# A change to a kernel

A Trainium2 kernel in Tile for eight cores. Each change is traced through the code before it is run; then its result is given, and at the end why.

## The inputs

From the reference program:

~~~python
kernel_name = 'mk_seq_preln_d2_jaxref_r8_324883'
~~~

The reference program's inputs, by name, type and shape, before any split over the cores:

~~~text
L0_attn_x: bfloat16 [2, 1024, 256]
L0_attn_W_attn: bfloat16 [256, 768]
L0_attn_W_proj: bfloat16 [256, 256]
L0_attn_lambda_q1: bfloat16 [256]
L0_attn_lambda_k1: bfloat16 [256]
L0_attn_lambda_q2: bfloat16 [256]
L0_attn_lambda_k2: bfloat16 [256]
L0_ffn_W_syn: bfloat16 [1024, 256]
L0_ffn_b_syn: bfloat16 [1024]
L0_ffn_W_out: bfloat16 [256, 1024]
L0_ffn_b_out: bfloat16 [256]
L0_ffn_gamma: bfloat16 [256]
L0_ffn_beta: bfloat16 [256]
L1_attn_Wq: bfloat16 [256, 2048]
L1_attn_Wk: bfloat16 [256, 2048]
L1_attn_Wv: bfloat16 [256, 2048]
L1_attn_Wo: bfloat16 [2048, 256]
L1_attn_bo: bfloat16 [256]
L1_ffn_w1: bfloat16 [256, 256]
L1_ffn_w3: bfloat16 [256, 256]
L1_ffn_w2: bfloat16 [256, 256]
L1_ffn_wr: bfloat16 [8, 256]
~~~

## The kernel

This version passes the check below.

~~~python
import ml_dtypes
import numpy as np
import concourse.bass as bass
import concourse.tile as tile
from concourse import mybir
BF = mybir.dt.bfloat16
F32 = mybir.dt.float32
ALU = mybir.AluOpType
ACT = mybir.ActivationFunctionType
AX = mybir.AxisListType
LAM_INIT = 0.2
EPS = 1e-5
AIM = 93.5
GAIN3 = 0.6
ZAIM = 1.33
DENS = 1024 * 0.1647
GROUP = [list(range(8))]
def input_shard_spec():
    return {"L0_attn_x": ("core_a", None, None)}
def _consts():
    ident = np.eye(128, dtype=np.float32)
    sel = np.zeros((2, 2, 2, 128, 128), np.float32)
    for p in range(2):
        for a in range(2):
            for g in range(2):
                for d in range(8):
                    qr = g * 64 + (2 * p + a) * 8 + d
                    kr = 32 + qr
                    e = 64 * a + g * 8 + d
                    sel[0, p, 0, qr, e] = 1
                    sel[0, p, 1, qr, e + 16] = 1
                    sel[0, p, 0, qr, e + 48] = 1
                    sel[1, p, 0, kr, e] = 1
                    sel[1, p, 0, kr, e + 16] = 1
                    sel[1, p, 1, kr, e + 48] = 1
    mats = [ident] + [sel[q, p, l] for q in range(2) for p in range(2) for l in range(2)]
    bfc = np.concatenate(mats, axis=1).astype(ml_dtypes.bfloat16)
    sc = 8 ** -0.5
    hs = np.zeros((64, 16, 128), np.float32)
    for e in range(128):
        for hp in range(16):
            hs[2 * hp + e // 64, hp, e] = 1
            hs[32 + 2 * hp + e // 64, hp, e] = 1
    hs = np.concatenate([hs[:, 0:8], hs[:, 8:16]], axis=0).reshape(128, 1024).astype(ml_dtypes.bfloat16)
    f = np.zeros((128, 3 + 128 + 17), np.float32)
    f[0:32, 0] = sc
    f[32:64, 0] = 1.0
    f[96:128, 0] = 1.0
    f[64:96, 1] = -sc
    for r in (32, 33, 96, 97):
        f[r, 2] = 1.0
    f[:, 3:131] = ident
    f[:, 131:148] = np.arange(17)
    bm = np.zeros((8, 128, 2), np.float32)
    for r in range(8):
        bm[r, :, r // 4] = 1.0 - LAM_INIT
    return bfc, f, bm, hs
def kernel(tc, ins, outs):
    nc = tc.nc
    out = outs[0]
    x = ins["L0_attn_x"]
    bfc_np, fc_np, bm_np, hs_np = _consts()
    hs_d = nc.inline_tensor(hs_np, name="hsel")
    bfc_d = nc.inline_tensor(bfc_np, name="bfc")
    fc_d = nc.inline_tensor(fc_np, name="fcc")
    bm_d = nc.inline_tensor(bm_np, name="bmask")
    PE, V, S, G = nc.tensor, nc.vector, nc.scalar, nc.gpsimd
    pid_v = nc.vector.partition_id()
    b4_v = nc.vector.snap((pid_v // 4) * 4)
    with tc.sbuf_pool(name="sb", bufs=1) as sb, tc.sbuf_pool(name="wk", bufs=2) as wk, \
            tc.psum_pool(name="ps", bufs=2) as ps:
        def ps_s(dt=F32, w=1024):
            return ps.tile([128, w], dt, name="s", tag="s", bufs=2)
        def ps_t(dt=F32, w=512):
            return ps.tile([128, w], dt, name="t", tag="t", bufs=3)
        def ps_o(dt=F32, w=512):
            return ps.tile([128, w], dt, name="o", tag="o", bufs=1)
        def ps_m(dt=F32, w=512):
            return ps.tile([128, w], dt, name="m", tag="t", bufs=3)
        ET = mybir.EngineType
        man = tc.manual_schedule(engines={ET.PE, ET.Activation, ET.DVE, ET.Pool, ET.SP})
        man.__enter__()
        S.preload_act_table_set("natural_log_exp_and_others")
        xb = sb.tile([128, 8, 256], BF, name="xb", tag="J4")
        idb = sb.tile([128, 128], BF, name="idb")
        for h in range(2):
            nc.sync.dma_start(out=xb[:, 4 * h:4 * h + 4, :],
                              in_=x[0, 512 * h:512 * h + 512, :].rearrange("(t p) e -> p t e", p=128))
            if h == 0:
                nc.sync.dma_start(out=idb[:], in_=bfc_d[:, 0:128])
        cb = sb.tile([128, bfc_np.shape[1]], BF, name="cb")
        fc = sb.tile([128, fc_np.shape[1]], F32, name="fc")
        lamv = sb.tile([128, 4, 2], BF, name="lamv")
        for i, n in enumerate(("q1", "k1", "q2", "k2")):
            G.dma_start(out=lamv[:, i, :], in_=ins["L0_attn_lambda_" + n].rearrange("(p c) -> p c", c=2))
        nc.sync.dma_start(out=fc[:], in_=fc_d[:])
        pid_a = nc.scalar.partition_id()
        j_a = nc.scalar.snap(pid_a % 4)
        wst = sb.tile([128, 2, 192], BF, name="wst")
        wa = ins["L0_attn_W_attn"].rearrange("(k p) n -> p k n", p=128)
        for k in range(2):
            nc.scalar.dma_start(out=wst[:, k, 0:128].rearrange("p (g c) -> p g c", g=4),
                                in_=wa[:, k, 0:512].rearrange("p (g c) -> p g c", g=4)[:, :, bass.ds(j_a * 32, 32)])
        nc.scalar.dma_start(out=wst[:, :, 128:192], in_=wa[:, :, bass.ds(j_a * 64 + 512, 64)])
        pid_s = nc.sync.partition_id()
        j_s = nc.sync.snap(pid_s % 4)
        nc.sync.dma_start(out=cb[:], in_=bfc_d[:])
        wsw = sb.tile([128, 4096], BF, name="wsw", tag="W8")
        wsyn = wsw[:, 0:2048].rearrange("p (t d) -> p t d", t=8)
        wout = wsw[:, 2048:4096].rearrange("p (t d) -> p t d", t=2)
        nc.sync.dma_start(out=wsyn, in_=ins["L0_ffn_W_syn"].rearrange("(t p) d -> p t d", p=128))
        nc.sync.dma_start(out=wout, in_=ins["L0_ffn_W_out"].rearrange("(t p) d -> p t d", p=128))
        bm = sb.tile([128, 2], F32, name="bm")
        nc.sync.dma_start(out=bm[:], in_=bm_d[bass.ds(pid_s, 1)].rearrange("o p c -> (o p) c"))
        xo = sb.tile([128, 2, 256], BF, name="xo")
        nc.sync.dma_start(out=xo[:], in_=x[0, bass.ds(j_s * 256, 256), :].rearrange("(t p) e -> p t e", p=128))
        wpj = sb.tile([128, 2, 256], BF, name="wpj")
        nc.sync.dma_start(out=wpj[:], in_=ins["L0_attn_W_proj"].rearrange("(k p) n -> p k n", p=128))
        bs8 = sb.tile([128, 8], BF, name="bs8")
        nc.sync.dma_start(out=bs8[:], in_=ins["L0_ffn_b_syn"].rearrange("(p c) -> p c", c=8))
        bsr = sb.tile([64, 1024], BF, name="bsr")
        G.memset(bsr[:], 0.0)
        for r in (0, 32):
            nc.sync.dma_start(out=bsr[r:r + 1, :], in_=ins["L0_ffn_b_syn"].rearrange("(o c) -> o c", o=1))
        w132 = sb.tile([128, 3, 2, 256], BF, name="w132")
        for i, n in enumerate(("w1", "w3", "w2")):
            nc.sync.dma_start(out=w132[:, i], in_=ins["L1_ffn_" + n].rearrange("(t p) d -> p t d", p=128))
        wr = sb.tile([8, 256], BF, name="wr")
        nc.sync.dma_start(out=wr[:], in_=ins["L1_ffn_wr"][:])
        vecs = sb.tile([128, 4, 256], BF, name="vecs")
        for i, n in enumerate(("L0_ffn_b_out", "L0_ffn_gamma", "L0_ffn_beta", "L1_attn_bo")):
            nc.sync.dma_start(out=vecs[:, i, :], in_=ins[n][:].partition_broadcast(128))
        wqkv = sb.tile([128, 3, 2, 2048], BF, name="wqkv")
        for i, n in enumerate(("Wk", "Wv", "Wq")):
            nc.sync.dma_start(out=wqkv[:, i], in_=ins["L1_attn_" + n].rearrange("(k p) n -> p k n", p=128))
        hsel = sb.tile([128, 1024], BF, name="hsel")
        nc.sync.dma_start(out=hsel[:], in_=hs_d[:])
        wo = sb.tile([128, 16, 256], BF, name="wo")
        nc.sync.dma_start(out=wo[:], in_=ins["L1_attn_Wo"].rearrange("(k p) n -> p k n", p=128))
        ident = idb[:]
        def sel(q, p, l):
            o = 128 * (1 + q * 4 + p * 2 + l)
            return cb[:, o:o + 128]
        identf = fc[:, 3:131]
        onesm = sb.tile([128, 128], BF, name="onesm")
        V.memset(onesm[:], 1.0 / 256)
        onesf = sb.tile([128, 128], F32, name="onesf")
        V.memset(onesf[:], 1.0)
        epst = sb.tile([128, 1], F32, name="epst")
        V.memset(epst[:], EPS)
        onesb5 = onesm[:].unsqueeze(1).to_broadcast([128, 4, 128])
        def busy(n):
            wp = ps_t()
            for i in range(n):
                PE.matmul(wp[:].rearrange("p (a b) -> p a b", a=4), onesm[:], onesb5, start=True, stop=True)
        busy(6)
        zt, qbz = [], []
        for i in range(2):
            z_ = sb.tile([128, 2, 2, 64], BF, name=f"ztile{i}")
            G.memset(z_[:], 0.0)
            zt.append(z_)
            b_ = sb.tile([128, 2, 128], BF, name=f"qbz{i}")
            qbz.append(b_)
        kvbd = [sb.tile([128, 8, 128], BF, name=f"kvbd{c}") for c in range(2)]
        ksb = sb.tile([128, 16, 2], BF, name="ksb")
        onesb = sb.tile([128, 1], BF, name="onesb")
        G.memset(onesb[:], 1.0)
        vaug = sb.tile([128, 8, 4, 17], BF, name="vaug")
        G.memset(vaug[:, :, :, 16:17], 1.0)
        xT = sb.tile([128, 2, 1024], BF, name="xT", tag="E4")
        st = sb.tile([128, 8, 6], F32, name="st")
        mv = sb.tile([128, 8, 2], F32, name="mv")
        r8 = sb.tile([128, 8], F32, name="r8")
        mps = ps_o()
        wc = sb.tile([128, 2, 192], F32, name="wc")
        whi = sb.tile([128, 2, 192], BF, name="whi")
        wlo = sb.tile([128, 2, 192], BF, name="wlo")
        tps = []
        for hf in range(2):
            tp = ps_t(BF, 1024)
            tps.append(tp)
            for t in range(4):
                for k in range(2):
                    PE.transpose(tp[:, (k * 4 + t) * 128:(k * 4 + t + 1) * 128],
                                 xb[:, 4 * hf + t, k * 128:(k + 1) * 128], ident)
        for k in range(2):
            PE.matmul(mps[:, 0:192], onesm[:], wst[:, k, :], start=k == 0, stop=k == 1)
        def stats(t):
            V.bn_stats(st[:, t, :], xb[:, t, :])
        def r_half(h):
            S.activation(r8[:, 4 * h:4 * h + 4], mv[:, 4 * h:4 * h + 4, 1], ACT.Ln, bias=epst[:])
            S.activation(r8[:, 4 * h:4 * h + 4], r8[:, 4 * h:4 * h + 4], ACT.Exp, scale=-0.5)
        def xT_half(h):
            S.copy(xT[:, :, h * 512:(h + 1) * 512], tps[h][:].rearrange("p (k q) -> p k q", k=2))
        lp = wk.tile([128, 2, 2], F32, name="lp")
        G.tensor_tensor(lp[:], lamv[:, 0:4:2, :], lamv[:, 1:4:2, :], ALU.mult)
        lr = wk.tile([128, 2], F32, name="lr")
        G.tensor_tensor(lr[:], lp[:, :, 0], lp[:, :, 1], ALU.add)
        lps = ps_t()
        PE.matmul(lps[:, 0:2], onesf[:], lr[:], start=True, stop=True)
        le = wk.tile([128, 2], F32, name="le")
        lam = wk.tile([128, 1], F32, name="lam")
        svec = sb.tile([128, 1], F32, name="svec")
        rbp = [ps_t() for h in range(2)]
        qk = [ps_s() for h in range(2)]
        def qk_mm(h):
            for n, (w, k) in enumerate(((whi, 0), (whi, 1), (wlo, 0), (wlo, 1))):
                PE.matmul(qk[h][:, 0:512], w[:, k, 0:128], xT[:, k, h * 512:(h + 1) * 512],
                          start=n == 0, stop=n == 3)
        def rb_mm(h):
            for t in range(4):
                PE.matmul(rbp[h][:, t * 128:(t + 1) * 128], r8[:, 4 * h + t:4 * h + t + 1].to_broadcast([128, 128]),
                          identf, start=True, stop=True)
        for t in range(4):
            stats(t)
        for t in range(4):
            V.bn_aggr(mv[:, t, :], st[:, t, :])
        xT_half(0)
        r_half(0)
        S.activation(le[:], lps[:, 0:2], ACT.Exp)
        G.tensor_tensor(lam[:], le[:, 0:1], le[:, 1:2], ALU.subtract)
        G.tensor_scalar(lam[:], lam[:], LAM_INIT, None, ALU.add)
        G.tensor_tensor(svec[:], fc[:, 1:2], lam[:], ALU.mult)
        G.tensor_tensor(svec[:], svec[:], fc[:, 0:1], ALU.add)
        for t in range(4, 7):
            stats(t)
        for k in range(2):
            V.tensor_tensor(wc[:, k, :], wst[:, k, :], mps[:, 0:192], ALU.subtract)
        V.tensor_copy(whi[:], wc[:])
        V.tensor_tensor(wlo[:], wc[:], whi[:], ALU.subtract)
        stats(7)
        for t in range(4, 8):
            V.bn_aggr(mv[:, t, :], st[:, t, :])
        rb_mm(0)
        qk_mm(0)
        rb = sb.tile([128, 1024], F32, name="rb", tag="B4")
        qkf = sb.tile([128, 1024], F32, name="qkf", tag="C4")
        qhi = sb.tile([128, 1024], BF, name="qhi", tag="Q2a")
        qlo = sb.tile([128, 1024], BF, name="qlo", tag="Q2b")
        def hs(h):
            return slice(h * 512, (h + 1) * 512)
        xT_half(1)
        S.activation(rb[:, hs(0)], rbp[0][:], ACT.Copy, scale=svec[:])
        V.tensor_tensor(qkf[:, hs(0)], qk[0][:, 0:512], rb[:, hs(0)], ALU.mult)
        r_half(1)
        S.copy(qhi[:, hs(0)], qkf[:, hs(0)])
        qk_mm(1)
        V.tensor_tensor(qlo[:, hs(0)], qkf[:, hs(0)], qhi[:, hs(0)], ALU.subtract)
        rb_mm(1)
        S.activation(rb[:, hs(1)], rbp[1][:], ACT.Copy, scale=svec[:])
        qa = [sb.tile([128, 1024], BF, name=f"qa{p}") for p in range(2)]
        ka = [sb.tile([128, 1024], BF, name=f"ka{p}") for p in range(2)]
        def expand(which, p, h, eng):
            dst = (qa, ka)[which][p]
            hs = slice(h * 512, (h + 1) * 512)
            e = ps_t()
            PE.matmul(e[:], sel(which, p, 0), qhi[:, hs], start=True, stop=False)
            PE.matmul(e[:], sel(which, p, 1), qlo[:, hs], start=False, stop=True)
            if eng is V:
                V.tensor_scalar(dst[:, hs], e[:], fc[:, 2:3] if which == 1 else 0.0, None, ALU.add)
            elif which == 1:
                S.activation(dst[:, hs], e[:], ACT.Identity, bias=fc[:, 2:3])
            else:
                S.copy(dst[:, hs], e[:])
        def v_proj():
            vps = ps_t()
            for t in range(8):
                for k in range(2):
                    PE.matmul(vps[:, t * 64:(t + 1) * 64], xT[:, k, t * 128:(t + 1) * 128], whi[:, k, 128:192],
                              start=k == 0, stop=k == 1)
            V.tensor_tensor(vaug[:, :, :, 0:16], vps[:].rearrange("p (t h d) -> p t h d", t=8, h=4),
                            r8[:].unsqueeze(2).unsqueeze(3).to_broadcast([128, 8, 4, 16]), ALU.mult)
        absum = sb.tile([128, 2], F32, name="absum")
        junk = sb.tile([128, 2048], BF, name="junk", tag="J4")
        sca = sb.tile([128, 2], F32, name="sca")
        thr = sb.tile([128, 2], F32, name="thr")
        nthr = sb.tile([128, 2], F32, name="nthr")
        tern = sb.tile([128, 4096], BF, name="tern", tag="T8")
        tsyn = tern[:, 0:2048]
        tout = tern[:, 2048:4096]
        ta = sb.tile([128, 2048], BF, name="ta", tag="D4")
        tb = sb.tile([128, 2048], BF, name="tb", tag="C4")
        def scales_a():
            S.activation(junk[:], wsw[:, 0:2048], ACT.Abs, accum_out=absum[:, 0:1])
            S.activation(junk[:], wsw[:, 2048:4096], ACT.Abs, accum_out=absum[:, 1:2])
        def scales_b():
            aps = ps_o()
            PE.matmul(aps[:, 0:2], onesf[:], absum[:], start=True, stop=True)
            asb = wk.tile([128, 2], F32, name="asb")
            S.copy(asb[:], aps[:, 0:2])
            G.tensor_scalar(sca[:], asb[:], 1.0 / (1024 * 256), None, ALU.mult)
            G.tensor_scalar(thr[:], sca[:], 1e-8, 0.5, ALU.add, ALU.mult)
            G.tensor_scalar(nthr[:], thr[:], -1.0, None, ALU.mult)
            G.tensor_scalar(rs1[:], sca[:, 0:1], 1e-30, None, ALU.max)
        def ternary(c, lo, hi, eng):
            sl = slice(c * 2048 + lo, c * 2048 + hi)
            eng.tensor_scalar(ta[:, lo:hi], wsw[:, sl], thr[:, c:c + 1], None, ALU.is_gt)
            eng.tensor_scalar(tb[:, lo:hi], wsw[:, sl], nthr[:, c:c + 1], None, ALU.is_lt)
            eng.tensor_tensor(tern[:, sl], ta[:, lo:hi], tb[:, lo:hi], ALU.subtract)
        tsT = sb.tile([128, 2, 1024], BF, name="tsT", tag="E4")
        toT = sb.tile([128, 8, 256], BF, name="toT")
        def tern_T(c, q, tp):
            for i in range(4 * q, 4 * q + 4):
                if c == 0:
                    k, t = i // 8, i % 8
                    src = tsyn[:, t * 256 + k * 128:t * 256 + (k + 1) * 128]
                else:
                    n, t = i // 2, i % 2
                    src = tout[:, t * 1024 + n * 128:t * 1024 + (n + 1) * 128]
                o = (i * 128) % tp.shape[1]
                PE.transpose(tp[:, o:o + 128], src, ident)
        fst = sb.tile([128, 3], F32, name="fst")
        jk8 = sb.tile([128, 8], F32, name="jk8")
        bsc = sb.tile([64, 1024], F32, name="bsc", tag="B4")
        bhl = sb.tile([64, 1024], BF, name="bhl")
        ones1 = sb.tile([64, 128], BF, name="ones1")
        rs1 = sb.tile([128, 1], F32, name="rs1")
        t0 = sb.tile([128, 1], F32, name="t0")
        sig = sb.tile([128, 1], F32, name="sig0")
        base0 = sb.tile([128, 1], F32, name="base0")
        astep = sb.tile([128, 2], F32, name="astep")
        dstep3 = sb.tile([128, 1], F32, name="dstep3")
        dstep = sb.tile([128, 1], F32, name="dstep")
        def stats_a():
            V.reciprocal(rs1[:], rs1[:])
            G.memset(ones1[:], 1.0)
            V.tensor_scalar(jk8[:], bs8[:], rs1[:], 0.0, ALU.mult, ALU.add, accum_out=fst[:, 1:2])
            V.scalar_tensor_tensor(jk8[:], jk8[:], 1.0, jk8[:], ALU.mult, ALU.mult, accum_out=fst[:, 2:3])
        def bias_ops():
            hv = (slice(0, 512), slice(512, 1024))
            for h in hv:
                yield lambda: G.tensor_scalar(bsc[:, h], bsr[:, h], rs1[0:64, :], None, ALU.mult)
            yield lambda: G.tensor_copy(bhl[:], bsc[:])
            for h in hv:
                yield lambda: G.tensor_tensor(bhl[32:33, h], bsc[32:33, h], bhl[32:33, h], ALU.subtract)
        def stats_b(sp):
            f3 = sb.tile([128, 3], F32, name="f3")
            V.tensor_scalar(f3[:], sp[:, 0:3], 1.0 / 1024, None, ALU.mult)
            nv = sb.tile([128, 1], F32, name="nv")
            V.scalar_tensor_tensor(nv[:], f3[:, 1:2], f3[:, 1:2], f3[:, 2:3], ALU.mult, ALU.subtract)
            V.tensor_tensor(nv[:], f3[:, 0:1], nv[:], ALU.subtract)
            V.tensor_scalar(nv[:], nv[:], 1e-20, None, ALU.max)
            S.activation(sig[:], nv[:], ACT.Ln)
            S.activation(sig[:], sig[:], ACT.Exp, scale=0.5)
            return f3
        def stats_c(f3):
            V.scalar_tensor_tensor(t0[:], sig[:], ZAIM, f3[:, 1:2], ALU.mult, ALU.add)
            V.scalar_tensor_tensor(base0[:], sig[:], ZAIM - AIM / DENS, f3[:, 1:2], ALU.mult, ALU.add)
            V.tensor_scalar(dstep[:], sig[:], 1.0 / DENS, None, ALU.mult)
            V.tensor_scalar(dstep3[:], sig[:], GAIN3 / DENS, None, ALU.mult)
            V.tensor_scalar(astep[:, 0:1], sig[:], AIM / DENS, None, ALU.mult)
            V.tensor_scalar(astep[:, 1:2], sig[:], GAIN3 * AIM / DENS, None, ALU.mult)
        send = sb.tile([128, 8, 128], BF, name="send")
        recv = sb.tile([128, 8, 128], BF, name="recv")
        mxs, ops, pts = {}, {}, {}
        def s_tile(n):
            u, p, h = n // 4, (n // 2) % 2, n % 2
            if u == 0:
                p, h = h, p
            if n % 4 == 0:
                mxs[u] = wk.tile([128, 2, 2, 2], F32, name="mx", tag="mx", bufs=3)
            tl = ps_s()
            for a in range(2):
                PE.matmul(tl[:, a * 512:(a + 1) * 512], qa[p][64 * a:64 * a + 64, u * 128:(u + 1) * 128],
                          ka[p][64 * a:64 * a + 64, h * 512:(h + 1) * 512], start=True, stop=True)
            V.tensor_reduce(mxs[u][:, p, :, h], tl[:].rearrange("p (a k) -> p a k", a=2), AX.X, ALU.max, negate=True)
        def z_ops(u, pp_=slice(0, 2)):
            z_ = zt[u % 2]
            mx = mxs[u]
            mm = wk.tile([128, 2, 2], F32, name="mm", tag="mm")
            V.tensor_tensor(mm[:, pp_], mx[:, pp_, :, 0], mx[:, pp_, :, 1], ALU.min)
            G.tensor_copy(z_[:, pp_, :, 32], mm[:, pp_])
            G.tensor_tensor(z_[:, pp_, :, 33], mm[:, pp_], z_[:, pp_, :, 32], ALU.subtract)
        def z_mm(u, ps_=(0, 1)):
            z_ = zt[u % 2]
            us = slice(u * 128, (u + 1) * 128)
            m = ps_m()
            for p in ps_:
                ms = slice(p * 128, (p + 1) * 128)
                PE.matmul(m[:, ms], sel(0, p, 0), qhi[:, us], start=True, stop=False)
                PE.matmul(m[:, ms], sel(0, p, 1), qlo[:, us], start=False, stop=False)
                PE.matmul(m[:, ms], z_[:, p].rearrange("p a c -> p (a c)"), ident, start=False, stop=True)
            n = len(ps_)
            S.copy(qbz[u % 2][:, ps_[0]:ps_[0] + n, :],
                   m[:, ps_[0] * 128:(ps_[0] + n) * 128].rearrange("p (b q) -> p b q", b=n))
        def st_pair(i):
            u, p, c = i // 8, (i // 4) % 2, (i // 2) % 2
            wide = i >= 52
            if wide:
                w = ps_s()
                tl = [w[:, 0:512], w[:, 512:1024]]
            else:
                tl = [ps_t()[:], ps_t()[:]]
            for kk in range(4):
                kt = 4 * c + kk
                for a in range(2):
                    r_ = slice(64 * a, 64 * a + 64)
                    PE.matmul(tl[a][:, kk * 128:(kk + 1) * 128], ka[p][r_, kt * 128:(kt + 1) * 128],
                              qbz[u % 2][r_, p, :], start=True, stop=True)
            if wide:
                pt = wk.tile([128, 1024], BF, name="ptw", tag="ptw", bufs=2)
                S.activation(pt[:], w[:], ACT.Exp)
                for a in range(2):
                    pts[i + a] = pt[:, a * 512:(a + 1) * 512]
            else:
                for a in range(2):
                    pt = wk.tile([128, 512], BF, name="pt", tag="pt", bufs=4)
                    S.activation(pt[:], tl[a], ACT.Exp)
                    pts[i + a] = pt[:]
        def pv(i):
            u, p, c, a = i // 8, (i // 4) % 2, (i // 2) % 2, i % 2
            h = 2 * p + a
            if i % 8 == 0:
                ops[u] = ps_o()
            for kk in range(4):
                PE.matmul(ops[u][:, h * 17:(h + 1) * 17], pts[i][:, kk * 128:(kk + 1) * 128],
                          vaug[:, 4 * c + kk, h, :], start=(i % 8 == 0 and kk == 0),
                          stop=(i % 8 == 7 and kk == 3), skip_group_check=True)
        osbs = {}
        def finish_a(u):
            osbs[u] = wk.tile([128, 4, 17], F32, name="osb", tag="osb")
            S.copy(osbs[u][:].rearrange("p h d -> p (h d)"), ops[u][:, 0:68])
        def finish_b(u):
            osb = osbs[u]
            E_ = V if u == 7 else G
            rcm = wk.tile([128, 2, 4], F32, name="rcm")
            rc = wk.tile([128, 4], F32, name="rc")
            V.reciprocal(rc[:], osb[:, :, 16])
            E_.tensor_tensor(rcm[:], bm[:].unsqueeze(2).to_broadcast([128, 2, 4]),
                            rc[:].unsqueeze(1).to_broadcast([128, 2, 4]), ALU.mult)
            s, c = u // 2, (u % 2) * 64
            for b in range(2):
                E_.tensor_tensor(send[:, 4 * b + s, c:c + 64].rearrange("p (h d) -> p h d", h=4), osb[:, :, 0:16],
                                rcm[:, b, :].unsqueeze(2).to_broadcast([128, 4, 16]), ALU.mult)
        fin = []
        expand(0, 0, 0, S)
        expand(1, 0, 0, V)
        V.tensor_tensor(qkf[:, hs(1)], qk[1][:, 0:512], rb[:, hs(1)], ALU.mult)
        expand(0, 1, 0, S)
        expand(1, 1, 0, S)
        S.copy(qhi[:, hs(1)], qkf[:, hs(1)])
        bops = bias_ops()
        zp = None
        for n in range(32 + 7):
            if n < 32:
                s_tile(n)
                if n == 29:
                    z_ops(7, slice(0, 1))
                elif n == 31:
                    z_ops(7, slice(1, 2))
                elif n % 4 == 3:
                    z_ops(n // 4)
            if n == 0:
                V.tensor_tensor(qlo[:, hs(1)], qkf[:, hs(1)], qhi[:, hs(1)], ALU.subtract)
            if n == 1:
                expand(1, 0, 1, S)
                expand(1, 1, 1, S)
            if n == 2:
                scales_a()
            if n == 3:
                v_proj()
            if n == 4:
                expand(0, 0, 1, S)
                expand(0, 1, 1, S)
            for u in fin:
                finish_b(u)
            fin = []
            if n == 32:
                z_mm(7, (0,))
            if n == 33:
                z_mm(7, (1,))
            if 31 <= n < 35:
                busy(2)
            g = n - 6
            if 0 <= g < 32:
                st_pair(2 * g)
            if 1 <= g < 33:
                for i in (2 * g - 2, 2 * g - 1):
                    pv(i)
                    if i % 8 == 7:
                        finish_a(i // 8)
                        fin.append(i // 8)
            if n % 4 == 1 and 5 <= n < 33:
                z_mm((n - 5) // 4)
            if n == 5:
                scales_b()
            if n == 7:
                stats_a()
            if n in (8, 9, 12, 13, 16):
                next(bops)()
            if n in (17, 20, 24):
                k = (17, 20, 24).index(n)
                ternary(0, k * 256, k * 256 + 256, G)
            if n == 28:
                G.memset(ksb[:], 0.0)
            if n == 32:
                ternary(0, 768, 2048, V)
                ternary(1, 0, 2048, V)
                tsp = []
            if 34 <= n < 38:
                if n % 2 == 0:
                    tsp.append(ps_t(BF, 1024))
                tern_T(0, n - 34, tsp[-1])
                if n % 2 == 1:
                    k = len(tsp) - 1
                    V.tensor_copy(tsT[:, k, :], tsp[k][:])
        for u in fin:
            finish_b(u)
        zp = [ps_s()]
        S.activation(junk[:], tsyn, ACT.Abs, accum_out=fst[:, 0:1])
        zp.append(ps_s())
        def bias_mm(t):
            for h in range(2):
                PE.matmul(zp[t][:, h * 512:(h + 1) * 512], ones1[:], bhl[:, h * 512:(h + 1) * 512],
                          start=True, stop=False, skip_group_check=True)
        bias_mm(0)
        toTf = toT[:].rearrange("p a b -> p (a b)")
        for h in range(2):
            tp = ps_t(BF, 1024)
            for q in range(2):
                tern_T(1, 2 * h + q, tp)
            V.tensor_copy(toTf[:, h * 1024:(h + 1) * 1024], tp[:])
        bias_mm(1)
        with tc.collective(replica_groups=GROUP, shared_outs=[recv[:]], sems=1) as cc:
            (rs,) = cc.sems
            inc = cc.remote_dma_broadcast_einops(recv[:], send[:], remote_sem=rs, rearrange="R P S F -> S P R F")
            cc.wait_inc(rs, inc, acquire=[recv[:]])
        G.memset(kvbd[0][:], 0.0)
        G.memset(kvbd[1][:], 0.0)
        def rstd(r, var):
            S.activation(r, var, ACT.Ln, bias=epst[:])
            S.activation(r, r, ACT.Exp, scale=-0.5)
        def transp(dst, src, eng=None):
            tp = ps_t(BF, 1024)
            for k in range(2):
                for t in range(2):
                    PE.transpose(tp[:, (k * 2 + t) * 128:(k * 2 + t + 1) * 128], src[:, t, k * 128:(k + 1) * 128],
                                 ident)
            (eng or V.tensor_copy)(dst[:].rearrange("p a b -> p (a b)"), tp[:, 0:512])
        attT = sb.tile([128, 2, 256], BF, name="attT")
        x1 = sb.tile([128, 2, 256], F32, name="x1")
        xf = sb.tile([128, 2, 256], F32, name="xf")
        xfb = sb.tile([128, 2, 256], BF, name="xfb")
        xfT = sb.tile([128, 2, 256], BF, name="xfT")
        s6 = sb.tile([128, 2, 6], F32, name="s6")
        m2 = sb.tile([128, 2, 2], F32, name="m2")
        r2 = sb.tile([128, 2], F32, name="r2")
        att = sb.tile([128, 2, 256], BF, name="att")
        for t in range(2):
            V.tensor_tensor(att[:, t, :].rearrange("p (j c) -> p j c", j=4), recv[:, 0:4, t * 64:(t + 1) * 64],
                            recv[:, 4:8, t * 64:(t + 1) * 64], ALU.add)
            tp = ps_t(BF, 1024)
            for k in range(2):
                PE.transpose(tp[:, k * 128:(k + 1) * 128], att[:, t, k * 128:(k + 1) * 128], ident)
            (V.tensor_copy if t == 1 else S.copy)(attT[:, :, t * 128:(t + 1) * 128],
                                                  tp[:, 0:256].rearrange("p (k q) -> p k q", k=2))
        pps = []
        for t in range(2):
            pp = ps_t()
            pps.append(pp)
            for k in range(2):
                PE.matmul(pp[:, 0:256], attT[:, k, t * 128:(t + 1) * 128], wpj[:, k, :], start=k == 0, stop=k == 1)
        busy(5)
        def x1_a(t):
            V.bn_stats(s6[:, t, :], x1[:, t, :])
            V.bn_aggr(m2[:, t, :], s6[:, t, :])
            rstd(r2[:, t:t + 1], m2[:, t, 1:2])
        def x1_b(t):
            V.tensor_scalar(xfb[:, t, :], x1[:, t, :], m2[:, t, 0:1], r2[:, t:t + 1], ALU.subtract, ALU.mult)
            tp = ps_t(BF, 1024)
            for k in range(2):
                PE.transpose(tp[:, k * 128:(k + 1) * 128], xfb[:, t, k * 128:(k + 1) * 128], ident)
            (V.tensor_copy if t == 1 else S.copy)(xfT[:, :, t * 128:(t + 1) * 128],
                                                  tp[:, 0:256].rearrange("p (k q) -> p k q", k=2))
        for t in range(2):
            V.tensor_tensor(x1[:, t, :], pps[t][:, 0:256], xo[:, t, :], ALU.add)
            if t == 0:
                x1_a(0)
        def z_mm2(t):
            for h in range(2):
                for k in range(2):
                    PE.matmul(zp[t][:, h * 512:(h + 1) * 512], xfT[:, k, t * 128:(t + 1) * 128],
                              tsT[:, k, h * 512:(h + 1) * 512], start=False, stop=k == 1, skip_group_check=True)
        x1_b(0)
        x1_a(1)
        z_mm2(0)
        x1_b(1)
        z_mm2(1)
        sp = ps_o()
        PE.matmul(sp[:, 0:3], onesf[:], fst[:], start=True, stop=True)
        f3 = stats_b(sp)
        for t in range(2):
            G.tensor_scalar(xf[:, t, :], x1[:, t, :], m2[:, t, 0:1], r2[:, t:t + 1], ALU.subtract, ALU.mult)
        G.tensor_tensor(xf[:], xf[:], vecs[:, 0, :].unsqueeze(1).to_broadcast([128, 2, 256]), ALU.add)
        stats_c(f3)
        zs = sb.tile([128, 2, 1024], F32, name="zs", tag="Q8")
        jv = sb.tile([128, 1024], BF, name="jv", tag="Q2a")
        js = sb.tile([128, 1024], BF, name="js", tag="Q2b")
        zm = sb.tile([128, 2, 1024], F32, name="zm", tag="A8")
        cand = sb.tile([128, 2, 72], F32, name="cand")
        m17 = sb.tile([128, 2, 17], F32, name="m17")
        cn = sb.tile([128, 2, 4], F32, name="cn")
        tt = sb.tile([128, 2, 3], F32, name="tt")
        ntt = sb.tile([128, 2, 3], F32, name="ntt")
        dd = sb.tile([128, 2, 3], F32, name="dd")
        thz = sb.tile([128, 2], F32, name="thz")
        zb = sb.tile([128, 2, 1024], BF, name="zb", tag="D4")
        S.copy(zb[:, 0, :], zp[0][:])
        S.copy(zb[:, 1, :], zp[1][:])
        for t in range(2):
            S.copy(zs[:, t, :], zp[t][:])
        def count(t, n, thr_):
            V.tensor_scalar(jv[:], zb[:, t, :], thr_, None, ALU.is_ge, ALU.add, accum_out=cn[:, t, n:n + 1])
        def step(t, n):
            base = base0[:] if n == 0 else dd[:, t, n - 1:n]
            V.tensor_scalar(tt[:, t, n:n + 1], cn[:, t, n:n + 1], dstep3[:] if n == 2 else dstep[:], base,
                            ALU.mult, ALU.add)
            if n < 2:
                V.tensor_scalar(dd[:, t, n:n + 1], tt[:, t, n:n + 1], astep[:, n:n + 1], None, ALU.subtract)
        hid = sb.tile([128, 2, 1024], BF, name="hid", tag="B4")
        hT = sb.tile([128, 8, 256], BF, name="hT", tag="C4")
        def segmax(t, g):
            V.max(cand[:, t, g * 8:(g + 1) * 8], zm[:, t, g * 128:(g + 1) * 128])
        def mask(t):
            if t == 1:
                G.tensor_tensor(zm[:, t, :], js[:], zs[:, t, :], ALU.mult)
                return
            V.scalar_tensor_tensor(zm[:, t, :], zs[:, t, :], tt[:, t, 2:3], zs[:, t, :], ALU.is_lt, ALU.mult)
        def exact(t):
            S.activation(js[:], zp[t][:], ACT.Sign, bias=tt[:, t, 2:3], scale=-1.0, accum_out=cn[:, t, 3:4])
        def pick_ops(t):
            yield lambda: V.max(m17[:, t, 1:9], cand[:, t, 0:64])
            yield lambda: V.tensor_scalar(dd[:, t, 2:3], cn[:, t, 3:4], 0.5, 102.0 - 512.0, ALU.mult, ALU.add)
            yield lambda: V.match_replace(zm[:, t, 0:64], m17[:, t, 1:9], cand[:, t, 0:64], 0.0)
            yield lambda: V.max(m17[:, t, 9:17], zm[:, t, 0:64])
            yield lambda: V.scalar_tensor_tensor(cand[:, t, 0:17], fc[:, 131:148], dd[:, t, 2:3], m17[:, t, :],
                                                 ALU.is_equal, ALU.mult, accum_out=thz[:, t:t + 1])
            yield lambda: V.tensor_scalar(thz[:, t:t + 1], thz[:, t:t + 1], 0.0, None, ALU.max)
        yps = {}
        def hid_T(t):
            yps[t] = ps_o() if t == 0 else ps_m()
            for h in range(2):
                tp = ps_s(BF, 2048)
                for n in range(4):
                    c = (4 * h + n) * 128
                    PE.transpose(tp[:, n * 128:(n + 1) * 128], hid[:, t, c:c + 128], ident)
                S.copy(hT[:, 4 * h:4 * h + 4, t * 128:(t + 1) * 128],
                       tp[:, 0:512].rearrange("p (n q) -> p n q", n=4))
            for n in range(8):
                PE.matmul(yps[t][:, 0:256], hT[:, n, t * 128:(t + 1) * 128], toT[:, n, :], start=n == 0, stop=n == 7)
        def make_hid(t):
            V.scalar_tensor_tensor(hid[:, t, :], zs[:, t, :], thz[:, t:t + 1], zs[:, t, :], ALU.is_ge, ALU.mult)
        x2 = sb.tile([128, 2, 256], F32, name="x2")
        hb = sb.tile([128, 2, 256], BF, name="hb")
        sc2 = sb.tile([128, 1], F32, name="sc2")
        G.tensor_tensor(sc2[:], sca[:, 0:1], sca[:, 1:2], ALU.mult)
        G.tensor_tensor(x1[:], x1[:], vecs[:, 2, :].unsqueeze(1).to_broadcast([128, 2, 256]), ALU.add)
        ys = [wk.tile([128, 256], F32, name="y", tag="y") for t in range(2)]
        def ln_stats(t, src):
            V.bn_stats(s6[:, t, :], src)
            V.bn_aggr(m2[:, t, :], s6[:, t, :])
            rstd(r2[:, t:t + 1], m2[:, t, 1:2])
        def y_a(t):
            V.scalar_tensor_tensor(ys[t][:], yps[t][:, 0:256], sc2[:], xf[:, t, :], ALU.mult, ALU.add)
            ln_stats(t, ys[t][:])
            V.scalar_tensor_tensor(ys[t][:], ys[t][:], m2[:, t, 0:1], vecs[:, 1, :], ALU.subtract, ALU.mult)
        def y_b(t):
            V.scalar_tensor_tensor(x2[:, t, :], ys[t][:], r2[:, t:t + 1], x1[:, t, :], ALU.mult, ALU.add)
            ln_stats(t, x2[:, t, :])
        def y_c(t):
            V.tensor_scalar(hb[:, t, :], x2[:, t, :], m2[:, t, 0:1], r2[:, t:t + 1], ALU.subtract, ALU.mult)
        def cnt(t, n):
            count(t, n, t0[:] if n == 0 else tt[:, t, n - 1:n])
        w132T = sb.tile([128, 3, 2, 256], BF, name="w132T")
        wrT = sb.tile([128, 2, 8], BF, name="wrT")
        def w_T(i):
            tp = ps_t(BF, 1024)
            for k in range(2):
                for t in range(2):
                    PE.transpose(tp[:, (k * 2 + t) * 128:(k * 2 + t + 1) * 128],
                                 w132[:, i, t, k * 128:(k + 1) * 128], ident)
            if i == 0:
                for k in range(2):
                    PE.transpose(tp[:, 512 + k * 8:512 + (k + 1) * 8], wr[:, k * 128:(k + 1) * 128], ident[0:8, 0:8])
                S.copy(wrT[:].rearrange("p a b -> p (a b)"), tp[:, 512:528])
            S.activation(w132T[:, i].rearrange("p a b -> p (a b)"), tp[:, 0:512], ACT.Copy,
                         scale=1.0 if i == 0 else 0.5)
        cnt(0, 0)
        step(0, 0)
        cnt(0, 1)
        cnt(1, 0)
        step(0, 1)
        step(1, 0)
        cnt(0, 2)
        cnt(1, 1)
        step(0, 2)
        exact(0)
        step(1, 1)
        mask(0)
        cnt(1, 2)
        segmax(0, 0)
        step(1, 2)
        exact(1)
        for i in range(3):
            w_T(i)
        mask(1)
        for g in range(1, 8):
            segmax(0, g)
        for t in range(2):
            V.tensor_copy(m17[:, t, 0:1], tt[:, t, 2:3])
        for op in pick_ops(0):
            op()
        make_hid(0)
        hid_T(0)
        for g in range(8):
            segmax(1, g)
        for op in pick_ops(1):
            op()
        make_hid(1)
        y_a(0)
        hid_T(1)
        y_b(0)
        y_c(0)
        busy(14)
        y_a(1)
        y_b(1)
        y_c(1)
        hbT = sb.tile([128, 2, 256], BF, name="hbT")
        transp(hbT, hb)
        man.__exit__(None, None, None)
        man = tc.manual_schedule(engines={ET.PE, ET.Activation, ET.DVE})
        man.__enter__()
        kn = sb.tile([128, 2, 2048], BF, name="kn", tag="T8")
        vn = sb.tile([128, 2, 2048], BF, name="vn", tag="W8")
        qT = sb.tile([128, 16, 256], BF, name="qT", tag="Q8")
        def evac(dst, src, eng, relu):
            if eng is V:
                (V.tensor_scalar(dst, src, 0.0, None, ALU.max) if relu else V.tensor_copy(dst, src))
            else:
                S.activation(dst, src, ACT.Relu if relu else ACT.Copy)
        def unit(mode, fill, dst, relu):
            if mode == "t":
                for h in range(2):
                    tl = ps_t()
                    fill(h, tl[:])
                    evac(dst[:, h * 512:(h + 1) * 512], tl[:], V if h == 0 else S, relu)
            else:
                tl = ps_s()
                for h in range(2):
                    fill(h, tl[:, h * 512:(h + 1) * 512])
                evac(dst, tl[:], V if mode == "V" else S, relu)
        def proj(i, t, c, mode):
            def fill(h, o):
                cs = c * 1024 + h * 512
                for k in range(2):
                    PE.matmul(o, hbT[:, k, t * 128:(t + 1) * 128], wqkv[:, i, k, cs:cs + 512],
                              start=k == 0, stop=k == 1)
            unit(mode, fill, (kn, vn)[i][:, t, c * 1024:(c + 1) * 1024], i == 0)
        def qproj(g, mode):
            def fill(h, o):
                for i in range(2):
                    f = g * 4 + 2 * h + i
                    for k in range(2):
                        PE.matmul(o[:, i * 256:(i + 1) * 256], wqkv[:, 2, k, f * 128:(f + 1) * 128], hbT[:, k, :],
                                  start=k == 0, stop=k == 1)
            unit(mode, fill, qT[:, g * 4:(g + 1) * 4, :].rearrange("p a b -> p (a b)"), True)
        kvs = [sb.tile([128, 512 + 32 * (1 - c)], BF, name=f"kvs{c}") for c in range(2)]
        kva = [sb.tile([128, 8, 512 + 32 * (1 - c)], BF, name=f"kva{c}", tag=f"ex{c}") for c in range(2)]
        ksall = kva[0][:, :, 512:544]
        def gather(dst, src):
            with tc.collective(replica_groups=GROUP, shared_outs=[dst], sems=1) as cc:
                (rs,) = cc.sems
                inc = cc.remote_dma_broadcast_einops(dst, src, remote_sem=rs, repeat="R p f -> S p R f")
                cc.wait_inc(rs, inc, acquire=[dst])
        def kv_half(c):
            for b in range(2):
                pp = ps_t()
                for i in range(4):
                    hp = c * 8 + 4 * b + i
                    for t in range(2):
                        PE.matmul(pp[:, i * 128:(i + 1) * 128], vn[:, t, hp * 128:(hp + 1) * 128],
                                  kn[:, t, hp * 128:(hp + 1) * 128], start=t == 0, stop=t == 1)
                pv_ = pp[:].rearrange("p (a b e) -> p a b e", a=4, b=2)
                kv_ = kvs[c][:, 256 * b:256 * b + 256].rearrange("p (a e) -> p a e", a=4)
                for r in range(2):
                    r_ = slice(64 * r, 64 * r + 64)
                    (V.tensor_copy if b == 0 else S.copy)(kv_[r_], pv_[r_, :, r, :])
        proj(0, 0, 0, "V")
        proj(0, 1, 0, "S")
        proj(1, 0, 0, "t")
        proj(1, 1, 0, "V")
        proj(0, 0, 1, "S")
        proj(0, 1, 1, "t")
        kv_half(0)
        ksp = ps_o()
        for hp in range(16):
            for t in range(2):
                PE.matmul(ksp[:, hp:hp + 1], kn[:, t, hp * 128:(hp + 1) * 128], onesb[:, 0:1],
                          start=t == 0, stop=t == 1)
        V.tensor_copy(kvs[0][:, 512:528], ksp[:, 0:16])
        V.tensor_tensor(kvs[0][:, 528:544], ksp[:, 0:16], kvs[0][:, 512:528], ALU.subtract)
        gather(kva[0][:], kvs[0][:])
        proj(1, 0, 1, "V")
        proj(1, 1, 1, "t")
        qproj(0, "S")
        kv_half(1)
        gather(kva[1][:], kvs[1][:])
        def kvsum(c):
            k01 = sb.tile([128, 2, 512], BF, name=f"k01{c}")
            yield lambda: V.tensor_tensor(k01[:], kva[c][:, bass.ds(b4_v, 2), 0:512],
                                          kva[c][:, bass.ds(b4_v + 2, 2), 0:512], ALU.add)
            k01v = k01[:].rearrange("p r (a e) -> p r a e", a=8)
            for hf in range(2):
                prt = slice(64 * hf, 64 * hf + 64)
                yield lambda: V.tensor_tensor(kvbd[c][prt, :, 64 * hf:64 * hf + 64], k01v[prt, 0], k01v[prt, 1],
                                              ALU.add)
        w2 = sb.tile([128, 16, 256], BF, name="w2", tag="T8")
        def w2_unit(g, mode):
            def fill(h, o):
                for i in range(2):
                    hp = g * 4 + 2 * h + i
                    PE.matmul(o[:, i * 256:(i + 1) * 256], kvbd[hp // 8][:, hp % 8, :], wo[:, hp, :], start=True, stop=True)
            unit(mode, fill, w2[:, g * 4:(g + 1) * 4, :].rearrange("p a b -> p (a b)"), False)
        for op in kvsum(0):
            op()
        qproj(1, "S")
        qproj(2, "t")
        ksum = sb.tile([128, 16], F32, name="ksum")
        V.tensor_reduce(ksum[:], ksall[:, bass.ds(b4_v, 4), :].rearrange("p r (l a) -> p a r l", l=2), AX.XY, ALU.add)
        for hf in range(2):
            V.tensor_copy(ksb[64 * hf:64 * hf + 64, :, hf], ksum[64 * hf:64 * hf + 64, :])
        qproj(3, "t")
        w2_unit(0, "S")
        dn = ps_o()
        for hp in range(16):
            for t in range(2):
                PE.matmul(dn[:, t * 32 + 2 * hp:t * 32 + 2 * hp + 2], qT[:, hp, t * 128:(t + 1) * 128], ksb[:, hp, :],
                          start=True, stop=True)
        w2_unit(1, "S")
        rd = sb.tile([128, 2, 32], F32, name="rd")
        rdb = sb.tile([128, 2, 4, 32], BF, name="rdb")
        V.tensor_scalar(rd[:].rearrange("p t h -> p (t h)"), dn[:, 0:64], 1e-6, None, ALU.max)
        V.reciprocal(rd[:], rd[:])
        rd2 = rd[:].unsqueeze(2).to_broadcast([128, 2, 2, 32])
        V.tensor_copy(rdb[:, :, 0::2, :], rd2)
        V.tensor_tensor(rdb[:, :, 1::2, :], rd2, rdb[:, :, 0::2, :], ALU.subtract)
        busy(4)
        rtp = ps_t(BF, 1024)
        for t in range(2):
            PE.transpose(rtp[:, t * 128:(t + 1) * 128], rdb[:, t].rearrange("p a h -> p (a h)"), ident)
        rdT = sb.tile([128, 256], BF, name="rdT")
        S.copy(rdT[:], rtp[:, 0:256])
        for op in kvsum(1):
            op()
        qn = sb.tile([128, 16, 256], BF, name="qn", tag="W8")
        bcs = sb.tile([128, 4, 512], BF, name="bcs", tag="A8")
        wops = [ps_o(), None]
        def norm(t, g):
            tl = [ps_t(), ps_s(w=512)]
            ts_ = slice(t * 128, (t + 1) * 128)
            for i in range(4):
                for a in range(2):
                    r_ = slice(64 * a, 64 * a + 64)
                    j = g * 4 + i
                    PE.matmul(tl[a][:, i * 128:(i + 1) * 128], hsel[r_, j * 128:(j + 1) * 128],
                              rdT[r_, ts_], start=True, stop=True)
            v_ = [tl[a][:].rearrange("p (i q) -> p i q", i=4) for a in range(2)]
            b_ = bcs[:, 2 * t + g, :].rearrange("p (i q) -> p i q", i=4)
            S.copy(b_, v_[1])
            V.tensor_tensor(qn[:, g * 4:g * 4 + 4, ts_], v_[0], qT[:, g * 4:g * 4 + 4, ts_], ALU.mult)
            V.tensor_tensor(qn[:, 8 + g * 4:12 + g * 4, ts_], b_, qT[:, 8 + g * 4:12 + g * 4, ts_], ALU.mult)
        norm(0, 0)
        w2_unit(2, "S")
        busy(2)
        norm(0, 1)
        w2_unit(3, "S")
        wops[1] = ps_m()
        def y_mm(t, g):
            for n in list(range(g * 4, g * 4 + 4)) + list(range(8 + g * 4, 12 + g * 4)):
                PE.matmul(wops[t][:, 0:256], qn[:, n, t * 128:(t + 1) * 128], w2[:, n, :],
                          start=n == 0, stop=n == 15)
        norm(1, 0)
        y_mm(0, 0)
        norm(1, 1)
        tnh = sb.tile([128, 1], F32, name="tnh")
        S.activation(tnh[:], epst[:], ACT.Tanh)
        y_mm(0, 1)
        y_mm(1, 0)
        y_mm(1, 1)
        x3 = sb.tile([128, 2, 256], F32, name="x3")
        x3b = sb.tile([128, 2, 256], BF, name="x3b")
        h3 = sb.tile([128, 2, 256], BF, name="h3")
        h3T = sb.tile([128, 2, 256], BF, name="h3T")
        h1T = sb.tile([128, 2, 256], BF, name="h1T")
        h2 = sb.tile([128, 2, 256], BF, name="h2")
        gt = sb.tile([128, 2, 8], BF, name="gt")
        G.tensor_tensor(x2[:], x2[:], vecs[:, 3, :].unsqueeze(1).to_broadcast([128, 2, 256]), ALU.add)
        ve = sb.tile([128, 2], F32, name="ve")
        mhalf = sb.tile([128, 1], F32, name="mhalf")
        G.memset(mhalf[:], -0.5)
        def x3_a(t):
            V.tensor_tensor(x3[:, t, :], wops[t][:, 0:256], x2[:, t, :], ALU.add)
            V.bn_stats(s6[:, t, :], x3[:, t, :])
            V.bn_aggr(m2[:, t, :], s6[:, t, :])
            V.tensor_scalar(ve[:, t:t + 1], m2[:, t, 1:2], EPS, None, ALU.add)
            G.tensor_tensor(r2[:, t:t + 1], ve[:, t:t + 1], mhalf[:], ALU.pow)
        def x3_b(t):
            V.tensor_scalar(h3[:, t, :], x3[:, t, :], m2[:, t, 0:1], r2[:, t:t + 1], ALU.subtract, ALU.mult)
            tp = ps_t(BF, 1024)
            for k in range(2):
                PE.transpose(tp[:, k * 128:(k + 1) * 128], h3[:, t, k * 128:(k + 1) * 128], ident)
            S.copy(h3T[:, :, t * 128:(t + 1) * 128], tp[:, 0:256].rearrange("p (k q) -> p k q", k=2))
        def silu_a(src):
            e = wk.tile([128, 256], F32, name="sig", tag="sig")
            S.activation(e[:], src, ACT.Tanh, scale=0.5)
            return e
        def silu_b(dst, e, src):
            if len(dst.shape) == 3:
                V.scalar_tensor_tensor(dst, e[:].rearrange("p (a b) -> p a b", a=2), 1.0,
                                       src.rearrange("p (a b) -> p a b", a=2), ALU.add, ALU.mult)
            else:
                V.scalar_tensor_tensor(dst, e[:], 1.0, src, ALU.add, ALU.mult)
        def ffn_a(t):
            ts_ = slice(t * 128, (t + 1) * 128)
            pp = ps_s()
            for i in range(2):
                for k in range(2):
                    PE.matmul(pp[:, i * 128:(i + 1) * 128], w132T[:, 0, k, i * 128:(i + 1) * 128], h3T[:, k, ts_],
                              start=k == 0, stop=k == 1)
            for k in range(2):
                PE.matmul(pp[:, 512:520], h3T[:, k, ts_], wrT[:, k, :], start=k == 0, stop=k == 1)
            return pp, silu_a(pp[:, 0:256])
        def ffn_a2(t, pe):
            silu_b(h1T[:, :, t * 128:(t + 1) * 128], pe[1], pe[0][:, 0:256])
        ges = {}
        def route_a(t, pp):
            lg = pp[:, 512:520]
            m8 = wk.tile([128, 8], F32, name="m8")
            V.max(m8[:], lg)
            nm = wk.tile([128, 1], F32, name="nm")
            V.tensor_scalar(nm[:], m8[:, 0:1], -1.0, None, ALU.mult)
            ges[t] = wk.tile([128, 8], F32, name="ge"), m8
            S.activation(ges[t][0][:], lg, ACT.Exp, bias=nm[:])
        def route_b(t, pp):
            ge, m8 = ges[t]
            gs = wk.tile([128, 1], F32, name="gs")
            V.scalar_tensor_tensor(ge[:], pp[:, 512:520], m8[:, 1:2], ge[:], ALU.is_ge, ALU.mult, accum_out=gs[:])
            V.reciprocal(gs[:], gs[:])
            V.tensor_scalar(gt[:, t, :], ge[:], gs[:], None, ALU.mult)
        def ffn_b(t):
            pp = ps_t()
            for k in range(2):
                PE.matmul(pp[:, 0:256], h1T[:, k, t * 128:(t + 1) * 128], w132T[:, 1, k, :], start=k == 0, stop=k == 1)
            silu_b(h2[:, t, :], silu_a(pp[:, 0:256]), pp[:, 0:256])
        x3_a(0)
        x3_b(0)
        x3_a(1)
        f0 = ffn_a(0)
        x3_b(1)
        for t in range(2):
            G.tensor_copy(x3b[:, t, :], x3[:, t, :])
        xall = sb.tile([128, 8, 512], BF, name="xall", tag="ex0")
        gather(xall[:], x3b[:].rearrange("p a b -> p (a b)"))
        ffn_a2(0, f0)
        route_a(0, f0[0])
        f1 = ffn_a(1)
        ffn_a2(1, f1)
        route_a(1, f1[0])
        route_b(0, f0[0])
        ffn_b(0)
        route_b(1, f1[0])
        ffn_b(1)
        yp = ps_o()
        for i in range(2):
            for t in range(2):
                PE.matmul(yp[:, i * 8:(i + 1) * 8], h2[:, t, i * 128:(i + 1) * 128], gt[:, t, :],
                          start=t == 0, stop=t == 1)
        ysb = sb.tile([128, 16], F32, name="ysb")
        V.tensor_copy(ysb[:], yp[:, 0:16])
        of = out.rearrange("a b c -> (a b) c")
        nc.sync.dma_start(out=of[8:128, :], in_=xall[8:128, 0, 0:256])
        nc.sync.dma_start(out=of[128:256, :], in_=xall[:, 0, 256:512])
        for r in range(1, 8):
            nc.sync.dma_start(out=of[r * 256:(r + 1) * 256, :].rearrange("(t p) e -> p t e", p=128),
                              in_=xall[:, r, :].rearrange("p (t e) -> p t e", t=2))
        yall = sb.tile([128, 8, 16], F32, name="yall")
        gather(yall[:], ysb[:])
        ytb = sb.tile([128, 16], BF, name="ytb")
        with nc.allow_low_precision("rounded once, after the sum"):
            V.tensor_reduce(ytb[:], yall[:].rearrange("p r f -> p f r"), AX.X, ALU.add)
        fp = ps_t()
        for k in range(2):
            PE.matmul(fp[0:8, 0:256], ytb[:, k * 8:(k + 1) * 8], w132T[:, 2, k, :], start=k == 0, stop=k == 1)
        fo = sb.tile([8, 256], BF, name="fo")
        V.tensor_tensor(fo[:], fp[0:8, 0:256], x3[0:8, 0, :], ALU.add)
        nc.sync.dma_start(out=of[0:8, :], in_=fo[:])
        man.__exit__(None, None, None)
~~~

## The check

Each version is built for the chip and then run in the instruction-level simulator with its race detector on. The run must end, and the outputs must be finite and agree with the reference within bounds. A version can fail by a data race, a semaphore race, a deadlock, NaN or inf, wrong values, a read of memory that it has not written, or a refusal by the build. The simulator fills memory that was never written with NaN and refuses most reads of bytes that still belong to an earlier tile. Tile gives a tile its slot at its first write; tiles of one tag take their slots in the order in which the code first writes them, while other ready work may be reordered; a deadlock over slots is found when the kernel is built.

## Change 1, to the kernel above

~~~diff
--- before.py
+++ after.py
@@ -374,12 +374,13 @@
         def z_mm(u, ps_=(0, 1)):
             z_ = zt[u % 2]
             us = slice(u * 128, (u + 1) * 128)
-            m = ps_m()
+            m = (ops[u - 1] if u else ps_o())[:, 256:512]
             for p in ps_:
                 ms = slice(p * 128, (p + 1) * 128)
-                PE.matmul(m[:, ms], sel(0, p, 0), qhi[:, us], start=True, stop=False)
-                PE.matmul(m[:, ms], sel(0, p, 1), qlo[:, us], start=False, stop=False)
-                PE.matmul(m[:, ms], z_[:, p].rearrange("p a c -> p (a c)"), ident, start=False, stop=True)
+                PE.matmul(m[:, ms], sel(0, p, 0), qhi[:, us], start=True, stop=False, skip_group_check=True)
+                PE.matmul(m[:, ms], sel(0, p, 1), qlo[:, us], start=False, stop=False, skip_group_check=True)
+                PE.matmul(m[:, ms], z_[:, p].rearrange("p a c -> p (a c)"), ident, start=False, stop=True,
+                          skip_group_check=True)
             n = len(ps_)
             S.copy(qbz[u % 2][:, ps_[0]:ps_[0] + n, :],
                    m[:, ps_[0] * 128:(ps_[0] + n) * 128].rearrange("p (b q) -> p b q", b=n))
@@ -581,18 +582,18 @@
                 for k in range(2):
                     PE.matmul(zp[t][:, h * 512:(h + 1) * 512], xfT[:, k, t * 128:(t + 1) * 128],
                               tsT[:, k, h * 512:(h + 1) * 512], start=False, stop=k == 1, skip_group_check=True)
+        sp = ps_o()
+        PE.matmul(sp[:, 0:3], onesf[:], fst[:], start=True, stop=True)
         x1_b(0)
         x1_a(1)
         z_mm2(0)
+        f3 = stats_b(sp)
         x1_b(1)
+        stats_c(f3)
         z_mm2(1)
-        sp = ps_o()
-        PE.matmul(sp[:, 0:3], onesf[:], fst[:], start=True, stop=True)
-        f3 = stats_b(sp)
         for t in range(2):
             G.tensor_scalar(xf[:, t, :], x1[:, t, :], m2[:, t, 0:1], r2[:, t:t + 1], ALU.subtract, ALU.mult)
         G.tensor_tensor(xf[:], xf[:], vecs[:, 0, :].unsqueeze(1).to_broadcast([128, 2, 256]), ALU.add)
-        stats_c(f3)
         zs = sb.tile([128, 2, 1024], F32, name="zs", tag="Q8")
         jv = sb.tile([128, 1024], BF, name="jv", tag="Q2a")
         js = sb.tile([128, 1024], BF, name="js", tag="Q2b")
~~~

### Trace

1. Hunks.
   - `z_mm`: `m` was its own tile of tag "t" (3 slots). It becomes columns 256:512 of `ops[u - 1]`, or of a fresh `ps_o()` for u = 0 (tag "o", 1 slot). Its three matmuls per p gain `skip_group_check=True`.
   - Second hunk: `sp = ps_o()` and its matmul move ahead of `x1_b(0)`. `stats_b` moves to after `z_mm2(0)`, and `stats_c` to before `z_mm2(1)`.

2. Does `ops[u - 1]` exist at each call? `pv(i)` runs in trip n with i = 2(n-7) and 2(n-7)+1, so `ops[u]` is made at n = 7+4u. `z_mm(u)` runs at n = 5+4u for u = 0..6. u = 1 is n = 9, and `ops[0]` dates from n = 7. u = 6 is n = 29, and `ops[5]` dates from n = 27. `z_mm(7, ...)` runs at n = 32 and 33, and `ops[6]` dates from n = 31. The key is always there.

3. Shapes and rules. A tag "o" tile is [128, 512] F32, one 2 KiB bank. Columns 256:512 hold p = 0 at 256:384 and p = 1 at 384:512, while PV uses 0:68. The bytes are disjoint, ScalarE may read PSUM, and the output dtype is unchanged.

4. Slots of "o" around u = 0: at n = 5 `z_mm(0)` takes the slot and its only reader is the `S.copy` into `qbz[0]`. `scales_b()` follows in the same trip and its `aps` takes the slot after that copy, then `ops[0]` at n = 7 after `S.copy(asb...)`. Each holder's reader stands earlier in the text, so no cycle appears.

5. Can ScalarE's read of 256:512 collide with TensorE's PV writes in the same bank? Both go through the same tile, and Tile serializes a same-bank pair of two engines within a tensor. The copy waits for `z_mm`, and the next `pv` waits for the copy. `z_mm` needs `z_ops(u)` from trip 4u+3, which is earlier. Neither a race nor a deadlock here.

6. What does `start=True` in `z_mm` do to the PV group of that bank? The PV group sets `start=(i % 8 == 0 and kk == 0)` once and then relies on the written-bits of columns 0:68 until i % 8 == 7. The Trainium skill's PSUM page says a first matmul clears the bits of the whole 2 KiB bank on the quadrants it writes, not just of its own columns, and that a later matmul without the flag overwrites where the bit is clear. `z_mm` writes 128 output partitions, so all four quadrants lose their bits.

7. Run u = 1. The engines are under `manual_schedule` with PE listed, so the written order holds, and matmuls complete in program order.
   - n = 7: pv(0), pv(1), the c = 0 parts of h = 0, 1. n = 8: pv(2), pv(3), their c = 1 parts.
   - n = 9: pv(4), pv(5), the c = 0 parts of h = 2, 3 in columns 34:68. Later in the same trip `z_mm(1)` clears the bank's bits and sets only columns 256:512.
   - n = 10: pv(6), pv(7) have start false. At kk = 0 columns 34:68 have clear bits, so the product overwrites the c = 0 sum; kk = 1..3 add.
   
   `finish_a(0)` then copies heads 2 and 3 summed over keys 512..1023 only, the denominator in column 16 included. Heads 0 and 1 keep their data, because only bits are cleared.

8. Middle trip, u = 4: n = 21, `ops[3]` made at n = 19; pv(28), pv(29) precede `z_mm(4)` and pv(30), pv(31) follow. Same loss. Last: `z_mm(7, (0,))` at n = 32 stands before that trip's pv(50), pv(51) and after pv(48), pv(49), so heads 0 and 1 of `ops[6]` lose keys 0..511. `z_mm(7, (1,))` at n = 33 precedes pv(52), whose columns start fresh; nothing more is lost. `ops[7]` alone is untouched.

9. Is the error masked? The denominator shrinks with the numerator, so values stay finite unless all kept exponentials underflow, which random inputs make unlikely. The result is a softmax over half the keys for two of four heads in seven of eight blocks, feeding the projection, a residual and a top-k selection.

10. Second hunk: `fst` columns 1:3 come from `stats_a` at n = 7, and column 0 from the `ACT.Abs` on `tsyn` before the collective. `sp` needs the "o" slot after `finish_a(7)`, at n = 38. The next `ps_o()` is in `hid_T(0)`, after `f3` is read. `sig` is written before `stats_c`. This hunk closes.

11. Forecast: the cleared bits of step 7 occur on every schedule and raise no error under `skip_group_check`. The outputs should be finite and wrong; the only doubts are a loose tolerance or an underflowed denominator.

Verdict before the run: it gives wrong values (chance of passing: 5 in 100).

### Result

The version produced NaN or inf.

~~~text
concourse.bass_interp.WorkerFailure: Worker process crashed during simulation: 1 (exit code 1), 2 (exit code 1), 3 (exit code 1), 4 (exit code 1), 5 (exit code 1), 6 (exit code 1), 7 (exit code 1), 8 (exit code 1)
Worker 1 raised bass_rust.NonfiniteError: rc_568 has 262 nonfinite elements, 25.5859375%
(The other workers' errors are in this exception's `raised`, and on stderr.)
~~~

## Trying a fix

Step 7 found it. `rc_568` is `V.reciprocal` of column 16, whose c = 0 sum was lost; as step 9 allowed, kept exponentials likely underflow to zero. Heads 2 and 3, in about half the rows, fit 25.5859375% (262 elements). Clearing must stay with `pv` for u > 0.

~~~diff
--- before.py
+++ after.py
@@ -378,5 +378,5 @@
             for p in ps_:
                 ms = slice(p * 128, (p + 1) * 128)
-                PE.matmul(m[:, ms], sel(0, p, 0), qhi[:, us], start=True, stop=False, skip_group_check=True)
+                PE.matmul(m[:, ms], sel(0, p, 0), qhi[:, us], start=u == 0, stop=False, skip_group_check=True)
                 PE.matmul(m[:, ms], sel(0, p, 1), qlo[:, us], start=False, stop=False, skip_group_check=True)
                 PE.matmul(m[:, ms], z_[:, p].rearrange("p a c -> p (a c)"), ident, start=False, stop=True,
~~~

The first `pv` of `ops[u - 1]` clears the whole bank, so columns 256:512 have clear bits and the first `z_mm` product overwrites there, leaving 0:68 intact. Each 128-column part is used once per tile, `z_mm(7)` included; u = 0 keeps its own start. PSUM space is unchanged. The remaining risk is a fault in the unreached second hunk, whose slot order looks sound. Chance of passing: 91 in 100.

The patched version passed the check.

The pass confirms that the start flag of `z_mm` was the fault, and the finite run fits the underflow account without proving its details. The count given for it fits: `rc` is [128, 4], so heads 2 and 3 hold 256 of its 512 elements, and it is read broadcast to [128, 2, 4], which is the total of 1024 that 262 elements at 25.5859375% imply. The share fits about half the rows of two heads, but the message names neither heads nor rows and does not settle this. The patch cures it: `z_mm` stays in the "o" bank and no order is added. At u = 0 the start for p = 1 is kept, which is harmless since p = 0 is complete. A separate `ps_m()` tile would also serve, but gives up the first hunk. The patched version was not run on a chip.

## Why change 1 failed

The rule is the one in the Trainium skill's PSUM page: a start clears the written-bits of the whole 2 KiB bank on its quadrants, and a matmul without it overwrites where they are clear. The PV group's first start leaves columns 256:512 clear, so for u > 0 the z group needs none. A chip would lose the sums too, without an error. In the original kernel a separate `ps_m()` tile protected these lines.

The trace in hindsight. Steps 6 to 8 reached the fault, and their trips and indices recount correctly. Step 9 went wrong. It said values stay finite "unless all kept exponentials underflow, which random inputs make unlikely", without testing the score range.

The printed code gave reason for doubt. `z_ops` takes `mx[:, pp_, :, 0]` and `mx[:, pp_, :, 1]` together, so a row's kept half need not hold any exponential near 1. The splits `qhi`/`qlo`, `whi`/`wlo` and the two-part maximum in `z_` suggest scores large enough that the rounding to one bf16 value would matter. The input scale is not printed, so a zero sum could be made probable but not certain. Step 11 repeated the error by treating the underflow as a leftover doubt. Step 10 stands: the patched version keeps the moved `sp`, `stats_b` and `stats_c`, and passed with them.

To carry over. When a matmul group moves into a bank where another group is still open, check whether its start flag clears the other's written-bits. If the lost part feeds a softmax denominator whose maximum covers all keys, weigh a zero sum and inf, not only wrong values.
